# Reshaped lead-in of the first tile: fewer, larger work-ahead steps, regrouped field transposes and repeats, and a delayed store of the gathered rows

A Trainium2 kernel in raw Bass, reviewed for correctness before it was run.

## The reference

~~~python
import numpy as np
import jax
import jax.numpy as jnp
def _softmax(x, axis=-1):
    return jax.nn.softmax(x, axis=axis)
def _gelu(x):
    return jax.nn.gelu(x, approximate=True)
def _silu(x):
    return jax.nn.silu(x)
def _sigmoid(x):
    return jax.nn.sigmoid(x)
def _layernorm(x, axis=-1, eps=1e-05):
    m = jnp.mean(x, axis=axis, keepdims=True)
    v = jnp.var(x, axis=axis, keepdims=True)
    return (x - m) / jnp.sqrt(v + eps)
def _scatter_add(tgt, idx, src, axis=0):
    return tgt.at[idx].add(src)
def _segment_sum(src, seg, n):
    return jax.ops.segment_sum(src, seg, n)
kernel_name = 'mk_dlrm_tower_d1_rec_r8_39e909'
def setup_inputs(seed: int=0):
    np.random.seed(seed)
    _w = jnp.asarray
    def _rec_inputs():
        import jax
        import jax.numpy as jnp
        _tk = jax.random.key(seed)
        ids = jnp.stack([jax.random.randint(jax.random.fold_in(_tk, 200 + f), (1024,), 0, v, jnp.int32) for f, v in enumerate([125000, 1250, 1000, 1250, 12500, 1250, 12500, 12500, 1250, 1250, 1250, 12500, 12500, 12500, 1250, 12500, 12500, 1000, 1250, 1250, 1250, 1000, 1000, 1000, 1250, 1250, 1000, 1000, 1250, 1000, 1250, 1000, 1000])], axis=1)
        tbl_0 = 0.05 * jax.random.normal(jax.random.fold_in(_tk, 500 + 0), (125000, 128), jnp.float32)
        tbl_1 = 0.05 * jax.random.normal(jax.random.fold_in(_tk, 500 + 1), (1250, 128), jnp.float32)
        tbl_2 = 0.05 * jax.random.normal(jax.random.fold_in(_tk, 500 + 2), (1000, 128), jnp.float32)
        tbl_3 = 0.05 * jax.random.normal(jax.random.fold_in(_tk, 500 + 3), (1250, 128), jnp.float32)
        tbl_4 = 0.05 * jax.random.normal(jax.random.fold_in(_tk, 500 + 4), (12500, 128), jnp.float32)
        tbl_5 = 0.05 * jax.random.normal(jax.random.fold_in(_tk, 500 + 5), (1250, 128), jnp.float32)
        tbl_6 = 0.05 * jax.random.normal(jax.random.fold_in(_tk, 500 + 6), (12500, 128), jnp.float32)
        tbl_7 = 0.05 * jax.random.normal(jax.random.fold_in(_tk, 500 + 7), (12500, 128), jnp.float32)
        tbl_8 = 0.05 * jax.random.normal(jax.random.fold_in(_tk, 500 + 8), (1250, 128), jnp.float32)
        tbl_9 = 0.05 * jax.random.normal(jax.random.fold_in(_tk, 500 + 9), (1250, 128), jnp.float32)
        tbl_10 = 0.05 * jax.random.normal(jax.random.fold_in(_tk, 500 + 10), (1250, 128), jnp.float32)
        tbl_11 = 0.05 * jax.random.normal(jax.random.fold_in(_tk, 500 + 11), (12500, 128), jnp.float32)
        tbl_12 = 0.05 * jax.random.normal(jax.random.fold_in(_tk, 500 + 12), (12500, 128), jnp.float32)
        tbl_13 = 0.05 * jax.random.normal(jax.random.fold_in(_tk, 500 + 13), (12500, 128), jnp.float32)
        tbl_14 = 0.05 * jax.random.normal(jax.random.fold_in(_tk, 500 + 14), (1250, 128), jnp.float32)
        tbl_15 = 0.05 * jax.random.normal(jax.random.fold_in(_tk, 500 + 15), (12500, 128), jnp.float32)
        tbl_16 = 0.05 * jax.random.normal(jax.random.fold_in(_tk, 500 + 16), (12500, 128), jnp.float32)
        tbl_17 = 0.05 * jax.random.normal(jax.random.fold_in(_tk, 500 + 17), (1000, 128), jnp.float32)
        tbl_18 = 0.05 * jax.random.normal(jax.random.fold_in(_tk, 500 + 18), (1250, 128), jnp.float32)
        tbl_19 = 0.05 * jax.random.normal(jax.random.fold_in(_tk, 500 + 19), (1250, 128), jnp.float32)
        tbl_20 = 0.05 * jax.random.normal(jax.random.fold_in(_tk, 500 + 20), (1250, 128), jnp.float32)
        tbl_21 = 0.05 * jax.random.normal(jax.random.fold_in(_tk, 500 + 21), (1000, 128), jnp.float32)
        tbl_22 = 0.05 * jax.random.normal(jax.random.fold_in(_tk, 500 + 22), (1000, 128), jnp.float32)
        tbl_23 = 0.05 * jax.random.normal(jax.random.fold_in(_tk, 500 + 23), (1000, 128), jnp.float32)
        tbl_24 = 0.05 * jax.random.normal(jax.random.fold_in(_tk, 500 + 24), (1250, 128), jnp.float32)
        tbl_25 = 0.05 * jax.random.normal(jax.random.fold_in(_tk, 500 + 25), (1250, 128), jnp.float32)
        tbl_26 = 0.05 * jax.random.normal(jax.random.fold_in(_tk, 500 + 26), (1000, 128), jnp.float32)
        tbl_27 = 0.05 * jax.random.normal(jax.random.fold_in(_tk, 500 + 27), (1000, 128), jnp.float32)
        tbl_28 = 0.05 * jax.random.normal(jax.random.fold_in(_tk, 500 + 28), (1250, 128), jnp.float32)
        tbl_29 = 0.05 * jax.random.normal(jax.random.fold_in(_tk, 500 + 29), (1000, 128), jnp.float32)
        tbl_30 = 0.05 * jax.random.normal(jax.random.fold_in(_tk, 500 + 30), (1250, 128), jnp.float32)
        tbl_31 = 0.05 * jax.random.normal(jax.random.fold_in(_tk, 500 + 31), (1000, 128), jnp.float32)
        tbl_32 = 0.05 * jax.random.normal(jax.random.fold_in(_tk, 500 + 32), (1000, 128), jnp.float32)
        _rk = jax.random.fold_in(_tk, 7)
        r_gnn_feature = -0.00340659 + 1.00146 * jax.random.normal(jax.random.fold_in(_rk, 101), (1024, 128), jnp.float32)
        W_top1 = 0.051031 * jax.random.normal(jax.random.fold_in(_tk, 801), (384, 512), jnp.float32)
        W_top2 = 0.0441942 * jax.random.normal(jax.random.fold_in(_tk, 802), (512, 256), jnp.float32)
        W_top3 = 0.0625 * jax.random.normal(jax.random.fold_in(_tk, 803), (256, 1), jnp.float32)
        b_top1 = jnp.zeros((512,), jnp.float32)
        b_top2 = jnp.zeros((256,), jnp.float32)
        return (r_gnn_feature, ids, tbl_0, tbl_1, tbl_2, tbl_3, tbl_4, tbl_5, tbl_6, tbl_7, tbl_8, tbl_9, tbl_10, tbl_11, tbl_12, tbl_13, tbl_14, tbl_15, tbl_16, tbl_17, tbl_18, tbl_19, tbl_20, tbl_21, tbl_22, tbl_23, tbl_24, tbl_25, tbl_26, tbl_27, tbl_28, tbl_29, tbl_30, tbl_31, tbl_32, W_top1, b_top1, W_top2, b_top2, W_top3)
    r_gnn_feature, ids, tbl_0, tbl_1, tbl_2, tbl_3, tbl_4, tbl_5, tbl_6, tbl_7, tbl_8, tbl_9, tbl_10, tbl_11, tbl_12, tbl_13, tbl_14, tbl_15, tbl_16, tbl_17, tbl_18, tbl_19, tbl_20, tbl_21, tbl_22, tbl_23, tbl_24, tbl_25, tbl_26, tbl_27, tbl_28, tbl_29, tbl_30, tbl_31, tbl_32, W_top1, b_top1, W_top2, b_top2, W_top3 = _rec_inputs()
    def _L0_rec_setup():
        import jax, jax.numpy as jnp
        import numpy as np
        B, F, D, A = (1024, 33, 128, 128)
        key = jax.random.key(seed)
        k1, k2, k3, k4 = jax.random.split(key, 4)
        gnn_feature = jax.random.normal(k1, (B, A), dtype=jnp.float32)
        x = jax.random.normal(k2, (B, F, D), dtype=jnp.float32)
        lim = 1.0 / np.sqrt(D)
        attn_W = jax.random.uniform(k3, (A, D), minval=-lim, maxval=lim, dtype=jnp.float32)
        attn_b = jax.random.uniform(k4, (A,), minval=-lim, maxval=lim, dtype=jnp.float32)
        return {'gnn_feature': gnn_feature, 'x': x, 'attn_W': attn_W, 'attn_b': attn_b}
    _L0_rec_all = _L0_rec_setup()
    _L0_rec_in = {k: v for k, v in _L0_rec_all.items() if k in ('attn_W', 'attn_b')}
    del _L0_rec_all
    return {'r_gnn_feature': r_gnn_feature, 'ids': ids, 'tbl_0': tbl_0, 'tbl_1': tbl_1, 'tbl_2': tbl_2, 'tbl_3': tbl_3, 'tbl_4': tbl_4, 'tbl_5': tbl_5, 'tbl_6': tbl_6, 'tbl_7': tbl_7, 'tbl_8': tbl_8, 'tbl_9': tbl_9, 'tbl_10': tbl_10, 'tbl_11': tbl_11, 'tbl_12': tbl_12, 'tbl_13': tbl_13, 'tbl_14': tbl_14, 'tbl_15': tbl_15, 'tbl_16': tbl_16, 'tbl_17': tbl_17, 'tbl_18': tbl_18, 'tbl_19': tbl_19, 'tbl_20': tbl_20, 'tbl_21': tbl_21, 'tbl_22': tbl_22, 'tbl_23': tbl_23, 'tbl_24': tbl_24, 'tbl_25': tbl_25, 'tbl_26': tbl_26, 'tbl_27': tbl_27, 'tbl_28': tbl_28, 'tbl_29': tbl_29, 'tbl_30': tbl_30, 'tbl_31': tbl_31, 'tbl_32': tbl_32, 'W_top1': W_top1, 'b_top1': b_top1, 'W_top2': W_top2, 'b_top2': b_top2, 'W_top3': W_top3, 'L0_rec_attn_W': _L0_rec_in['attn_W'], 'L0_rec_attn_b': _L0_rec_in['attn_b']}
def reference(r_gnn_feature, ids, tbl_0, tbl_1, tbl_2, tbl_3, tbl_4, tbl_5, tbl_6, tbl_7, tbl_8, tbl_9, tbl_10, tbl_11, tbl_12, tbl_13, tbl_14, tbl_15, tbl_16, tbl_17, tbl_18, tbl_19, tbl_20, tbl_21, tbl_22, tbl_23, tbl_24, tbl_25, tbl_26, tbl_27, tbl_28, tbl_29, tbl_30, tbl_31, tbl_32, W_top1, b_top1, W_top2, b_top2, W_top3, L0_rec_attn_W, L0_rec_attn_b):
    import jax
    import jax.numpy as jnp
    def _L0_rec_ref(gnn_feature, x, attn_W, attn_b):
        import jax, jax.numpy as jnp
        import numpy as np
        B, F, D, A = (1024, 33, 128, 128)
        num_fields = x.shape[1]
        row, col = np.triu_indices(num_fields, k=1)
        inner = x[:, row] * x[:, col]
        fm = jax.nn.relu(jnp.einsum('bpd,ad->bpa', inner, attn_W) + attn_b)
        scores = jnp.einsum('ba,bpa->bp', gnn_feature, fm)
        attn = jax.nn.softmax(scores, axis=1)
        attn_output = jnp.einsum('bp,bpd->bd', attn, inner) * 100.0
        return jnp.concatenate([gnn_feature, attn_output], axis=1)
    e = jnp.stack([tbl_0[ids[:, 0]], tbl_1[ids[:, 1]], tbl_2[ids[:, 2]], tbl_3[ids[:, 3]], tbl_4[ids[:, 4]], tbl_5[ids[:, 5]], tbl_6[ids[:, 6]], tbl_7[ids[:, 7]], tbl_8[ids[:, 8]], tbl_9[ids[:, 9]], tbl_10[ids[:, 10]], tbl_11[ids[:, 11]], tbl_12[ids[:, 12]], tbl_13[ids[:, 13]], tbl_14[ids[:, 14]], tbl_15[ids[:, 15]], tbl_16[ids[:, 16]], tbl_17[ids[:, 17]], tbl_18[ids[:, 18]], tbl_19[ids[:, 19]], tbl_20[ids[:, 20]], tbl_21[ids[:, 21]], tbl_22[ids[:, 22]], tbl_23[ids[:, 23]], tbl_24[ids[:, 24]], tbl_25[ids[:, 25]], tbl_26[ids[:, 26]], tbl_27[ids[:, 27]], tbl_28[ids[:, 28]], tbl_29[ids[:, 29]], tbl_30[ids[:, 30]], tbl_31[ids[:, 31]], tbl_32[ids[:, 32]]], axis=1)
    z = _L0_rec_ref(r_gnn_feature, e, L0_rec_attn_W, L0_rec_attn_b)
    z = z.reshape(z.shape[0], -1)
    h = jnp.concatenate([z, r_gnn_feature], axis=1)
    h = jnp.maximum(h @ W_top1 + b_top1, 0.0)
    h = jnp.maximum(h @ W_top2 + b_top2, 0.0)
    y = h @ W_top3
    return y
_drawn_inputs = setup_inputs
def setup_inputs(seed=0):
    import zlib
    import numpy as np
    out = dict(_drawn_inputs(seed))
    spreads = {'b_top1': (0.0, 0.464), 'b_top2': (0.0, 0.1)}
    factors = {'tbl_0': 8.0,
     'tbl_1': 8.0,
     'tbl_2': 8.0,
     'tbl_3': 8.0,
     'tbl_4': 8.0,
     'tbl_5': 8.0,
     'tbl_6': 8.0,
     'tbl_7': 8.0,
     'tbl_8': 8.0,
     'tbl_9': 8.0,
     'tbl_10': 8.0,
     'tbl_11': 8.0,
     'tbl_12': 8.0,
     'tbl_13': 8.0,
     'tbl_14': 8.0,
     'tbl_15': 8.0,
     'tbl_16': 8.0,
     'tbl_17': 8.0,
     'tbl_18': 8.0,
     'tbl_19': 8.0,
     'tbl_20': 8.0,
     'tbl_21': 8.0,
     'tbl_22': 8.0,
     'tbl_23': 8.0,
     'tbl_24': 8.0,
     'tbl_25': 8.0,
     'tbl_26': 8.0,
     'tbl_27': 8.0,
     'tbl_28': 8.0,
     'tbl_29': 8.0,
     'tbl_30': 8.0,
     'tbl_31': 8.0,
     'tbl_32': 8.0,
     'L0_rec_attn_W': 8.0,
     'L0_rec_attn_b': 8.0}
    for name, (base, spread) in spreads.items():
        noise = np.random.default_rng([zlib.crc32(name.encode()), seed]).standard_normal(out[name].shape)
        drawn = base * np.exp(spread * noise) if base else spread * noise
        out[name] = jnp.asarray(drawn.astype(out[name].dtype))
    for name, factor in factors.items():
        out[name] = (out[name] * factor).astype(out[name].dtype)
    return out
~~~

## The kernel before

This version passed the check below.

~~~python
import concourse.bass as bass
from concourse import mybir
from contextlib import ExitStack
FP32 = mybir.dt.float32
FP32R = mybir.dt.float32r
I32 = mybir.dt.int32
ALU = mybir.AluOpType
ACT = mybir.ActivationFunctionType
AX = mybir.AxisListType
def afm_tower(nc, gnn, ids, tables, w1, b1, w2, b2, w3, attn_w, attn_b, out):
    P = 128
    B, D = gnn.shape
    F = len(tables)
    T = B // P
    K = (F - 1) // 2
    FX = F + K
    PAIRS = K * F
    HALF = PAIRS // 2
    GROUPS = 4
    STEPS = P // GROUPS
    ALL = T * STEPS
    COLS = GROUPS * PAIRS
    CHUNKS = 5
    SLOTS = CHUNKS
    WIDE, THIN = 424, 416
    EDGES = ([0, 424, 848, 1272, 1696, 2112], [0, 416, 840, 1264, 1688, 2112])
    assert EDGES[0][-1] == EDGES[1][-1] == COLS and ALL % 2 == 0
    AHEAD, AHEAD_SAMPLES = 8, 16
    BEGIN = -(P // AHEAD_SAMPLES)
    AHEAD_PAIRS = AHEAD * AHEAD
    NEAR = AHEAD * (F - AHEAD)
    LEFT = GROUPS * (PAIRS - AHEAD_PAIRS)
    assert 2 * AHEAD == K
    H1, H2 = w1.shape[1], w2.shape[1]
    M1, M2 = H1 // P, H2 // P
    FU = 8
    XJ = -(-F // FU)
    I = F - 1
    QS = P // I
    FJ = 4
    FN = STEPS // FJ
    NATIVE_2 = (2, 5, 8, 11, 14, 17)
    NATIVE = [2 if S % STEPS in NATIVE_2 else 1 for S in range(ALL)]
    NATIVE[0], NATIVE[1] = 3, 2
    FIRST = 0
    def edges(S):
        if S < 0:
            return list(range(0, AHEAD_SAMPLES * AHEAD_PAIRS + 1, 512))
        if S < STEPS:
            return list(range(0, LEFT + 1, LEFT // 4))
        return EDGES[S % 2]
    def chunks(S):
        return len(edges(S)) - 1
    SPLIT = max(edges(S)[-1] - edges(S)[NATIVE[S]] for S in range(ALL))
    INNER_BUFS, HI_BUFS, FM_BUFS = 4, 3, 3
    RING = 3
    FIELDS_AT = (7, 10, 13, 16)
    XT_AT = (18, 20, 22, 24, 26)
    FIRST_XT_AT = {-5: 2, -2: 3, -1: 4}
    FIRST_REPEAT_AT = {-7: 0, -6: 1}
    MLP_AT = (19, 21, 23)
    MAX_AT, EXP_AT, INV_AT, SCALE_AT, TURN_AT = 1, 2, 2, 3, 4
    PART_END = [STEPS * (t + 1) for t in range(T - 1)] + [ALL - FN, ALL]
    def part_at(S, after):
        return PART_END.index(S - after) if S - after in PART_END else None
    LAST_FIELDS_AT = (ALL - 3, ALL - 2)
    def jobs_of(S):
        t, s = divmod(S, STEPS)
        jobs = []
        if s in FIELDS_AT and t > 0:
            jobs.append(("fields", t - 1, FIELDS_AT.index(s)))
        if S in FIRST_XT_AT:
            jobs.append(("x_t", 0, FIRST_XT_AT[S]))
        if s in XT_AT and 0 < t + 1 < T:
            jobs.append(("x_t", t + 1, XT_AT.index(s)))
        if s in MLP_AT and t > 0:
            jobs.append(("mlp", t - 1, MLP_AT.index(s)))
        if S in LAST_FIELDS_AT:
            jobs.append(("fields", T - 1, LAST_FIELDS_AT.index(S)))
        return jobs
    CHUNK_LIST = [(S, c) for S in range(BEGIN, ALL) for c in range(chunks(S))]
    CHUNK_NO = {chunk: n for n, chunk in enumerate(CHUNK_LIST)}
    PAIR_OF = [CHUNK_LIST[n:n + 2] for n in range(0, len(CHUNK_LIST), 2)]
    def hidden_by(S):
        return CHUNK_NO[S, chunks(S) - 1] + 1
    def relus_by(S):
        return CHUNK_NO[S, chunks(S) - 1] // 2 + 1
    def pairs_of_steps(S):
        return (S - BEGIN) // 2
    units = [("x_t", 0, c) for c in range(2)]
    for S in range(BEGIN, ALL):
        units += [("hidden", n, 0) for n, pair in enumerate(PAIR_OF) if pair[0][0] == S] + jobs_of(S)
    units += [("fields", T - 1, c) for c in (2, 3)] + [("mlp", T - 1, n) for n in range(3)]
    place = {u: n for n, u in enumerate(units)}
    ctx = ExitStack()
    with ctx:
        def sb(name, shape, dt=FP32):
            return ctx.enter_context(nc.sbuf_tensor(name, shape, dt))
        def pb(name, shape):
            return ctx.enter_context(nc.psum_tensor(name, shape, FP32))
        def sem(name):
            return ctx.enter_context(nc.semaphore(name))
        ids_all = sb("ids_all", [P, T, F], I32)
        x_rows = sb("x_rows", [P, F, D])
        xt = sb("xt", [D, 2, P, FX])
        plain = sb("products", [D, INNER_BUFS, COLS])
        inner = nc.alloc_sbuf_tensor_at("low_parts", [D, INNER_BUFS, COLS], FP32R, offset=nc.sbuf_base - INNER_BUFS * COLS * 4)
        inner_hi = sb("inner_hi", [D, HI_BUFS, SPLIT], FP32R)
        fm = sb("fm", [P, FM_BUFS, COLS])
        GB = 34 * (STEPS // 2 - 1) + 34
        gnn_blocks = sb("gnn_blocks", [P, GROUPS, GB])
        x_fields = sb("x_fields", [P, 2, FN, D])
        exp_pairs = sb("exp_pairs", [P, F * FX])
        attn = sb("attn", [P, I, I])
        attn_turned = sb("attn_turned", [P, STEPS, I])
        attn_t = sb("attn_t", [P, 2, QS, FN, I])
        w1_sb = sb("w1_sb", [P, 2, H1])
        w2_sb = sb("w2_sb", [P, M1, H2])
        w3_sb = sb("w3_sb", [P, M2])
        b1_sb = sb("b1_sb", [P, M1])
        b2_sb = sb("b2_sb", [P, M2])
        attn_wt = sb("attn_wt", [D, P])
        attn_wt_hi = sb("attn_wt_hi", [D, P], FP32R)
        attn_wt_lo = sb("attn_wt_lo", [D, P], FP32R)
        attn_b_sb = sb("attn_b_sb", [P, 1])
        gnn_t = sb("gnn_t", [P, B])
        pooled = sb("pooled", [D, P])
        h1 = sb("h1", [P, M1, P])
        h2 = sb("h2", [P, M2, P])
        y_row = sb("y_row", [1, P])
        ident = sb("ident", [P, P])
        neg_max = sb("neg_max", [P, 1])
        exp_sum = sb("exp_sum", [P, 1])
        inv_sum = sb("inv_sum", [P, 1])
        gnn_rows = x_fields[:, 0, 0:T, :]
        attn_w_rows = x_fields[:, 1, 0, :]
        weighted = attn[:].rearrange("p a b -> p (a b)").rearrange("p (b f) -> p b f", f=I)
        weighted_tail = plain[:, 0, 0:QS * FN * I].rearrange("p (b f) -> p b f", f=I)
        ring = [pb(f"ring{i}", [P, 2, 512]) for i in range(RING)]
        scores = pb("scores", [P, 2, 512])
        scores_v = scores[:, :, 0:HALF]
        x_dram = nc.dram_tensor("x_dram", (B, F, D), FP32, kind="Internal").ap()
        s_ids = sem("ids_loaded")
        s_gather = [sem(f"rows_gathered{c}") for c in range(XJ)]
        s_store = sem("rows_stored")
        s_fields = [sem(f"fields_loaded{i}") for i in range(2)]
        s_small = sem("small_inputs_loaded")
        s_weights = sem("mlp_weights_loaded")
        s_const = sem("constants_made")
        s_zero = sem("zeros_made")
        s_setup_t = sem("setup_transposed")
        s_setup = sem("setup_copied")
        s_blocks = sem("gnn_blocks_written")
        s_inner = sem("inner_ready")
        s_hi = sem("inner_hi_ready")
        s_lo = sem("inner_lo_ready")
        s_hidden = sem("hidden_ready")
        s_fm = sem("fm_ready")
        s_red = sem("two_steps_reduced")
        s_max = sem("max_ready")
        s_exp = sem("exp_ready")
        s_inv = sem("softmax_chain")
        s_repeat = sem("fields_repeated")
        s_attn = sem("attn_scaled")
        s_spread = [sem(f"attn_t_written{i}") for i in range(2)]
        s_tail_high = sem("tail_attn_high_rows_turned")
        s_tail_attn = sem("tail_attn_t_written")
        s_fields_done = sem("fields_filled")
        s_half = sem("half_of_last_fields_filled")
        s_mlp_done = sem("mlp_filled")
        s_xt_done = sem("x_t_filled")
        s_mlp_out = sem("mlp_evacuated")
        s_xt_out = sem("x_t_evacuated")
        s_weighted = sem("weighted_ready")
        s_pooled = sem("pooled_summed")
        s_half_weighted = sem("half_of_last_weighted_ready")
        s_half_pooled = sem("half_of_last_pooled_summed")
        s_pooled100 = sem("pooled_scaled")
        s_out = sem("out_stored")
        def slot(unit):
            return ring[place[unit] % RING]
        def taken_out(unit):
            kind, a, b = unit
            if kind == "hidden":
                return s_fm, a + 1
            if kind == "fields":
                return s_weighted, FJ * a + b + 1
            if kind == "mlp":
                return s_mlp_out, 3 * a + b + 1
            return s_xt_out, XJ * a + b + 1
        def fields_in(c):
            return min(FU, F - FU * c)
        def split_steps(S):
            return S - FIRST + 1
        def native_cols(S):
            return edges(S)[NATIVE[S]] if S >= 0 else edges(S)[-1]
        def chunk_place(S, c):
            return divmod(CHUNK_NO[S, c], 2)
        block = ctx.enter_context(nc.Block())
        @block.sync
        def _(sp):
            def load_fields(t, c, dst, signal):
                for q in range(QS):
                    first = t * P + QS * FN * c + q
                    rows = x_dram[first:first + QS * (FN - 1) + 1:QS, 1:F, :]
                    sp.dma_start(dst[q * I:(q + 1) * I], rows.rearrange("n f d -> f n d")).then_inc(signal, 16)
            def spread_attn(c):
                for q in range(QS):
                    own = slice(q * I, (q + 1) * I)
                    sp.dma_start(attn_t[own, c % 2, q], attn_turned[own, c * FN:(c + 1) * FN, :])\
                        .then_inc(s_spread[c % 2], 16)
            def store_rows(t):
                for c in range(XJ):
                    sp.wait_ge(s_gather[c], 16 * fields_in(c) * (t + 1))
                sp.dma_start(x_dram[t * P:(t + 1) * P, :, :], x_rows[:]).then_inc(s_store, 16)
            sp.dma_start(ids_all[:], ids.rearrange("(t p) f -> p t f", p=P)).then_inc(s_ids, 16)
            sp.dma_start(attn_w_rows, attn_w).then_inc(s_small, 16)
            sp.dma_start(gnn_rows, gnn.rearrange("(t p) a -> p t a", p=P)).then_inc(s_small, 16)
            sp.dma_start(attn_b_sb[:], attn_b.rearrange("(a n) -> a n", n=1), allow_slow_non_contiguous=True).then_inc(s_small, 16)
            sp.dma_start(w1_sb[:], w1[0:2 * P, :].rearrange("(k p) n -> p k n", p=P)).then_inc(s_weights, 16)
            sp.dma_start(h1[:].rearrange("p m b -> p (m b)"), w1[2 * P:3 * P, :]).then_inc(s_weights, 16)
            sp.dma_start(w2_sb[:], w2.rearrange("(k p) n -> p k n", p=P)).then_inc(s_weights, 16)
            sp.dma_start(w3_sb[:], w3.rearrange("(k p) n -> p (k n)", p=P), allow_slow_non_contiguous=True).then_inc(s_weights, 16)
            sp.dma_start(b1_sb[:], b1.rearrange("(m p) -> p m", p=P), allow_slow_non_contiguous=True).then_inc(s_weights, 16)
            sp.dma_start(b2_sb[:], b2.rearrange("(m p) -> p m", p=P), allow_slow_non_contiguous=True).then_inc(s_weights, 16)
            store_rows(0)
            store_rows(1)
            sp.wait_ge(s_setup_t, 2)
            sp.wait_ge(s_store, 16)
            load_fields(0, 0, x_fields[:, 0], s_fields[0])
            load_fields(0, 1, x_fields[:, 1], s_fields[1])
            for t in range(T - 1):
                sp.wait_ge(s_inv, 3 * (t + 1))
                spread_attn(0)
                spread_attn(1)
                for c in (2, 3):
                    sp.wait_ge(s_fields_done, FJ * t + c - 1)
                    load_fields(t, c, x_fields[:, c % 2], s_fields[c % 2])
                    spread_attn(c)
                if t + 2 < T:
                    store_rows(t + 2)
                sp.wait_ge(s_store, 16 * (t + 2))
                for c in (0, 1):
                    sp.wait_ge(s_fields_done, FJ * t + c + 3)
                    load_fields(t + 1, c, x_fields[:, c], s_fields[c])
            sp.wait_ge(s_inv, 3 * T)
            spread_attn(0)
            spread_attn(1)
            sp.wait_ge(s_fields_done, FJ * (T - 1) + 1)
            load_fields(T - 1, 2, x_fields[:, 0], s_fields[0])
            spread_attn(2)
            sp.wait_ge(s_fields_done, FJ * (T - 1) + 2)
            load_fields(T - 1, 3, x_fields[:, 1], s_fields[1])
            sp.wait_ge(s_out, 16 * T)
        @block.gpsimd
        def _(pool):
            def gather(t):
                for c in range(XJ):
                    if t > 0:
                        pool.wait_ge(s_xt_done, XJ * (t - 1) + c + 1)
                        pool.wait_ge(s_store, 16 * t)
                    for f in range(FU * c, FU * c + fields_in(c)):
                        nc.gpsimd.indirect_dma_start(
                            out=x_rows[:, f, :], out_offset=None, in_=tables[f],
                            in_offset=bass.IndirectOffsetOnAxis(ap=ids_all[:, t, f:f + 1], axis=0),
                        ).then_inc(s_gather[c], 16)
            nc.gpsimd.memset(ident[:], 1.0).then_inc(s_const, 1)
            pool.wait_ge(s_const, 1)
            nc.gpsimd.affine_select(out=ident[:], in_=ident[:], compare_op=ALU.is_equal, fill=0.0, base=0,
                                    pattern=[[-1, P]], channel_multiplier=1).then_inc(s_const, 1)
            pool.wait_ge(s_const, 2)
            pool.wait_ge(s_ids, 16)
            for t in range(T):
                gather(t)
        @block.scalar
        def _(act):
            def relu(n):
                act.wait_ge(s_hidden, 2 * n + 2)
                for S, c in PAIR_OF[n]:
                    if c == 0 and S - FM_BUFS >= BEGIN:
                        act.wait_ge(s_red, pairs_of_steps(S - FM_BUFS) + 1)
                (S0, c0), (S1, c1) = PAIR_OF[n]
                wide = edges(S0)[c0 + 1] - edges(S0)[c0]
                at = [S0 % FM_BUFS * COLS + edges(S0)[c0], S1 % FM_BUFS * COLS + edges(S1)[c1]]
                first = fm[:, 0, 0:1]
                dst = bass.AP(tensor=first.tensor, offset=first.offset + at[0],
                              ap=[first.ap[0], [at[1] - at[0], 2], [1, wide]])
                nc.scalar.activation(dst, slot(("hidden", n, 0))[:, :, 0:wide], ACT.Relu,
                                     bias=attn_b_sb[:, 0:1]).then_inc(s_fm, 1)
            def round_inner(S):
                act.wait_ge(s_inner, S - BEGIN + 1)
                if S >= HI_BUFS:
                    act.wait_ge(s_hidden, hidden_by(S - HI_BUFS))
                at, end = native_cols(S), edges(S)[-1]
                nc.scalar.copy(inner_hi[:, S % HI_BUFS, 0:end - at], plain[:, S % INNER_BUFS, at:end]).then_inc(s_hi, 1)
            def exps(p):
                act.wait_ge(s_max, p + 1)
                first = exp_pairs[:, 1:2]
                dst = bass.AP(tensor=first.tensor, offset=first.offset,
                              ap=[first.ap[0], [K // 2, 2], [1, K // 2], [FX + 1, F]])
                nc.scalar.activation(dst, scores_v.rearrange("b h (k i) -> b h k i", i=F), ACT.Exp,
                                     bias=neg_max[:, 0:1], accum_out=exp_sum[:, 0:1]).then_inc(s_exp, 1)
            def scale_attn(p):
                act.wait_ge(s_inv, 3 * p + 1)
                if p > 0:
                    act.wait_ge(s_pooled, FJ * p if p < T else FJ * T - 2)
                rows = I if p < T else K
                src = exp_pairs[:].rearrange("b (i c) -> b i c", c=FX)[:, 0:rows, 1:F]
                nc.scalar.activation(attn[:, 0:rows, :], src, ACT.Copy, scale=inv_sum[:, 0:1]).then_inc(s_attn, 1)
            def repeat(t, c):
                act.wait_ge(s_xt_out, XJ * t + c + 1)
                x = xt[:, t % 2]
                nc.scalar.copy(x[:, :, F + FU * c:F + FU * c + FU], x[:, :, FU * c:FU * c + FU]).then_inc(s_repeat, 1)
            def evacuate_xt(t, c):
                act.wait_ge(s_xt_done, XJ * t + c + 1)
                if t > 1:
                    act.wait_ge(s_weighted, FJ * (t - 1))
                n = fields_in(c)
                h = -(-n // 4)
                src = slot(("x_t", t, c))[:, 0:h, 0:min(n, 4) * P].rearrange("p h (f b) -> p b (h f)", b=P)
                dst = xt[:, t % 2, :, FU * c:FU * c + n]
                nc.scalar.copy(dst, src).then_inc(s_xt_out, 1)
            def evacuate_mlp(t, n):
                act.wait_ge(s_mlp_done, 3 * t + n + 1)
                src = slot(("mlp", t, n))
                if n < 2:
                    m, b, h = ((M1, b1_sb, h1), (M2, b2_sb, h2))[n]
                    for i in range(m - 1):
                        nc.scalar.activation(h[:, i, :], src[:, 0, i * P:(i + 1) * P], ACT.Relu, bias=b[:, i:i + 1])
                    nc.scalar.activation(h[:, m - 1, :], src[:, 0, (m - 1) * P:m * P], ACT.Relu, bias=b[:, m - 1:m])\
                        .then_inc(s_mlp_out, 1)
                    return
                if t > 0:
                    act.wait_ge(s_out, 16 * t)
                nc.scalar.copy(y_row[:], src[0:1, 0, 0:P]).then_inc(s_mlp_out, 1)
                act.wait_ge(s_mlp_out, 3 * t + 3)
                act.dma_start(out[t * P:(t + 1) * P, :].rearrange("b n -> n b"), y_row[:]).then_inc(s_out, 16)
            act.wait_ge(s_small, 48)
            act.wait_ge(s_weights, 96)
            act.wait_ge(s_setup, 3)
            nc.scalar.copy(attn_wt_hi[:], attn_wt[:]).then_inc(s_setup, 1)
            for c in range(2):
                evacuate_xt(0, c)
            for S in range(BEGIN, ALL):
                t, s = divmod(S, STEPS)
                out_now = [n for n, pair in enumerate(PAIR_OF) if pair[1][0] == S]
                relu(out_now[0])
                if part_at(S, EXP_AT) is not None:
                    exps(part_at(S, EXP_AT))
                if 2 <= S + 2 < ALL:
                    round_inner(S + 2)
                if part_at(S, SCALE_AT) is not None:
                    scale_attn(part_at(S, SCALE_AT))
                for n in out_now[1:]:
                    relu(n)
                if S in FIRST_REPEAT_AT:
                    repeat(0, FIRST_REPEAT_AT[S])
                for kind, of, c in jobs_of(S):
                    if kind == "x_t":
                        evacuate_xt(of, c)
                    if kind == "mlp":
                        evacuate_mlp(of, c)
                if S == -1:
                    round_inner(0)
                    round_inner(1)
                if 0 < t + 1 < T and s - 1 in XT_AT[0:K // FU]:
                    repeat(t + 1, XT_AT.index(s - 1))
            exps(T)
            scale_attn(T)
            act.wait_ge(s_tail_high, 2)
            act.wait_ge(s_inv, 3 * (T + 1))
            act.wait_ge(s_fields_done, FJ * T - 2)
            for q in range(QS // 2):
                own = slice(q * I, (q + 1) * I)
                nc.scalar.copy(attn_t[own, (FJ - 1) % 2, q], attn_turned[own, (FJ - 1) * FN:, :]).then_inc(s_tail_attn, 1)
            for n in range(3):
                evacuate_mlp(T - 1, n)
        @block.vector
        def _(dve):
            def product(S):
                if S - INNER_BUFS >= BEGIN:
                    dve.wait_ge(s_hidden, hidden_by(S - INNER_BUFS))
                if S < 0:
                    pieces = [((S - BEGIN) * AHEAD_SAMPLES, AHEAD_SAMPLES, 0, AHEAD, 1, AHEAD)]
                elif S < STEPS:
                    pieces = [(GROUPS * S, GROUPS, AHEAD, F - AHEAD, 1, AHEAD), (GROUPS * S, GROUPS, 0, F, AHEAD + 1, K - AHEAD)]
                else:
                    pieces = [(GROUPS * (S % STEPS), GROUPS, 0, F, 1, K)]
                end = 0
                for sample, samples, field, fields, near, distances in pieces:
                    x = xt[:, S // STEPS % 2 if S >= 0 else 0, sample:sample + samples, :]
                    a, b = x[:, :, field:field + fields], x[:, :, field + near:field + near + fields]
                    a = bass.AP(tensor=a.tensor, offset=a.offset, ap=[a.ap[0], a.ap[1], [0, distances], a.ap[2]])
                    b = bass.AP(tensor=b.tensor, offset=b.offset, ap=[b.ap[0], b.ap[1], [1, distances], b.ap[2]])
                    begin, end = end, end + samples * distances * fields
                    dst = plain[:, S % INNER_BUFS, begin:end].rearrange("d (g k f) -> d g k f", g=samples, k=distances)
                    last = nc.vector.tensor_tensor(dst, a, b, ALU.mult)
                last.then_inc(s_inner, 1)
            def rest_of_inner(S):
                dve.wait_ge(s_hi, split_steps(S))
                at, end = native_cols(S), edges(S)[-1]
                nc.vector.tensor_tensor(inner[:, S % INNER_BUFS, at:end], plain[:, S % INNER_BUFS, at:end],
                                        inner_hi[:, S % HI_BUFS, 0:end - at].bitcast(FP32), ALU.subtract).then_inc(s_lo, 1)
            def gnn_block(t):
                g = gnn_t[:, t * P:(t + 1) * P].rearrange("a (s j) -> a j s", j=GROUPS)
                low = gnn_blocks[:, :, 0:34 * (STEPS // 2 - 1) + 1:34]
                high = gnn_blocks[:, :, 32:32 + 33 * (STEPS // 2 - 1) + 1:33]
                nc.vector.tensor_scalar(low, g[:, :, 0:STEPS // 2], 1.0, None, ALU.mult)
                src = bass.AP(tensor=g.tensor, offset=g[:, :, STEPS - 1:STEPS].offset,
                              ap=[g.ap[0], g.ap[1], [-g.ap[2][0], STEPS // 2]])
                nc.vector.tensor_scalar(high, src, 1.0, None, ALU.mult).then_inc(s_blocks, 1)
            def row_max(p):
                dve.wait_ge(s_red, pairs_of_steps(PART_END[p]))
                nc.vector.tensor_reduce(neg_max[:, 0:1], scores_v, AX.XY, ALU.max, negate=True).then_inc(s_max, 1)
            def invert_sum(p):
                dve.wait_ge(s_exp, p + 1)
                nc.vector.reciprocal(inv_sum[:, 0:1], exp_sum[:, 0:1]).then_inc(s_inv, 1)
            def add_far(p):
                dve.wait_ge(s_attn, p + 1)
                pairs = exp_pairs[:].rearrange("b (i c) -> b i c", c=FX)
                far = attn[:, 0:K, K:I]
                nc.vector.scalar_tensor_tensor(far, pairs[:, K + 1:F, F:FX].rearrange("b j i -> b i j"), inv_sum[:, 0:1],
                                               far, ALU.mult, ALU.add).then_inc(s_inv, 1)
                dve.wait_ge(s_inv, 3 * p + 2)
            def turn_attn(p):
                add_far(p)
                nc.vector.transpose(attn_turned[:].rearrange("p n i -> p i n"), attn[:]).then_inc(s_inv, 1)
            def turn_last_attn():
                turned = attn_turned[:].rearrange("p n i -> p i n")
                src = exp_pairs[:].rearrange("b (i c) -> b i c", c=FX)[:, K:I, 1:F]
                dve.wait_ge(s_inv, 3 * T + 1)
                nc.vector.tensor_scalar(attn[:, K:I, :], src, inv_sum[:, 0:1], None, ALU.mult).then_inc(s_tail_high, 1)
                dve.wait_ge(s_tail_high, 1)
                dve.wait_ge(s_spread[0], 16 * QS * (FJ // 2 * (T - 1) + 2))
                nc.vector.transpose(turned[:, K:I, :], attn[:, K:I, :]).then_inc(s_tail_high, 1)
                add_far(T)
                nc.vector.transpose(turned[:, 0:K, :], attn[:, 0:K, :]).then_inc(s_inv, 1)
            def weigh(t, c):
                dve.wait_ge(s_fields_done, FJ * t + c + 1)
                if c > 0:
                    dve.wait_ge(s_pooled, FJ * t + c)
                own = slice(QS * FN * c, QS * FN * (c + 1))
                y = slot(("fields", t, c))[:].rearrange("d h c -> d (h c)").rearrange("d (b f) -> d b f", f=I)
                dst = weighted if (t, c) != (T - 1, 2) else weighted_tail
                nc.vector.tensor_tensor(dst, y, xt[:, t % 2, own, 0:I], ALU.mult).then_inc(s_weighted, 1)
            def sum_weighted(t, c):
                own = slice(QS * FN * c, QS * FN * (c + 1))
                dve.wait_ge(s_weighted, FJ * t + c + 1)
                if c == 0 and t > 0:
                    dve.wait_ge(s_mlp_done, 3 * (t - 1) + 1)
                src = weighted if (t, c) != (T - 1, 2) else weighted_tail
                nc.vector.tensor_reduce(pooled[:, own], src, AX.X, ALU.add).then_inc(s_pooled, 1)
                if c == FJ - 1:
                    dve.wait_ge(s_pooled, FJ * (t + 1))
                    nc.vector.tensor_scalar(pooled[:], pooled[:], 100.0, None, ALU.mult).then_inc(s_pooled100, 1)
            def last_weighted_sum():
                first, half = P - QS * FN, QS * FN // 2
                y = slot(("fields", T - 1, FJ - 1))
                for h in range(2):
                    own = slice(first + h * half, first + (h + 1) * half)
                    part = weighted[:, h * half:(h + 1) * half, :]
                    if h == 0:
                        dve.wait_ge(s_half, 1)
                    else:
                        dve.wait_ge(s_fields_done, FJ * T)
                    nc.vector.tensor_tensor(part, y[:, h, :].rearrange("d (b f) -> d b f", f=I), xt[:, (T - 1) % 2, own, 0:I],
                                            ALU.mult).then_inc(s_half_weighted if h == 0 else s_weighted, 1)
                    if h == 0:
                        dve.wait_ge(s_half_weighted, 1)
                    else:
                        dve.wait_ge(s_weighted, FJ * T)
                    nc.vector.tensor_reduce(pooled[:, own], part, AX.X, ALU.add)\
                        .then_inc(s_half_pooled if h == 0 else s_pooled, 1)
                    if h == 0:
                        sum_weighted(T - 1, 2)
                dve.wait_ge(s_half_pooled, 1)
                dve.wait_ge(s_pooled, FJ * T)
                nc.vector.tensor_scalar(pooled[:], pooled[:], 100.0, None, ALU.mult).then_inc(s_pooled100, 1)
            nc.vector.memset(gnn_blocks[:], 0.0).then_inc(s_zero, 1)
            nc.vector.memset(exp_pairs[:], 0.0).then_inc(s_zero, 1)
            nc.vector.memset(attn_t[:], 0.0).then_inc(s_zero, 1)
            dve.wait_ge(s_setup_t, 1)
            nc.vector.tensor_copy(gnn_t[:].rearrange("a (h b) -> a h b", h=2), ring[0][:]).then_inc(s_setup, 1)
            dve.wait_ge(s_setup_t, 2)
            nc.vector.tensor_copy(attn_wt[:], ring[1][:, 0, 0:P]).then_inc(s_setup, 2)
            dve.wait_ge(s_setup, 4)
            nc.vector.tensor_tensor(attn_wt_lo[:], attn_wt[:], attn_wt_hi[:].bitcast(FP32), ALU.subtract).then_inc(s_setup, 1)
            dve.wait_ge(s_zero, 3)
            dve.wait_ge(s_weights, 96)
            nc.vector.tensor_tensor(w1_sb[:, 0, :], w1_sb[:, 0, :], h1[:].rearrange("p m b -> p (m b)"), ALU.add)\
                .then_inc(s_setup, 1)
            gnn_block(0)
            dve.wait_ge(s_xt_out, 2)
            for S in range(BEGIN, BEGIN + 3):
                product(S)
            for S in range(BEGIN, ALL):
                t, s = divmod(S, STEPS)
                if 0 <= S + 1 < ALL:
                    rest_of_inner(S + 1)
                weighs = [job for job in (jobs_of(S - 1) if S > 0 else []) if job[0] == "fields"]
                for _, of, c in weighs:
                    weigh(of, c)
                if part_at(S, TURN_AT) is not None:
                    turn_attn(part_at(S, TURN_AT))
                if S + 3 < ALL:
                    if (S + 3) % STEPS == 0:
                        dve.wait_ge(s_xt_out, XJ * (t + 2))
                        dve.wait_ge(s_repeat, K // FU * (t + 2))
                    product(S + 3)
                for _, of, c in weighs:
                    sum_weighted(of, c)
                if part_at(S, MAX_AT) is not None:
                    row_max(part_at(S, MAX_AT))
                if s == MAX_AT and t > 0:
                    gnn_block(t)
                if part_at(S, INV_AT) is not None:
                    invert_sum(part_at(S, INV_AT))
            row_max(T)
            invert_sum(T)
            turn_last_attn()
            dve.wait_ge(s_inv, 3 * (T + 1))
            dve.wait_ge(s_tail_high, 2)
            dve.wait_ge(s_fields_done, FJ * T - 2)
            for q in range(QS // 2, QS):
                own = slice(q * I, (q + 1) * I)
                nc.vector.tensor_copy(attn_t[own, (FJ - 1) % 2, q], attn_turned[own, (FJ - 1) * FN:, :]).then_inc(s_tail_attn, 1)
            weigh(T - 1, 2)
            last_weighted_sum()
        @block.tensor
        def _(pe):
            def claim(unit):
                n = place[unit] - RING
                if n >= 0:
                    pe.wait_ge(*taken_out(units[n]))
            def hidden(S):
                pe.wait_ge(s_inner, S - BEGIN + 1)
                for c in range(chunks(S)):
                    begin, end = edges(S)[c:c + 2]
                    n, h = chunk_place(S, c)
                    dst = slot(("hidden", n, 0))[:, h, 0:end - begin]
                    if h == 0:
                        claim(("hidden", n, 0))
                    if S < 0 or c < NATIVE[S]:
                        nc.tensor.matmul(dst, attn_wt[:], plain[:, S % INNER_BUFS, begin:end], start=True, stop=True)\
                            .then_inc(s_hidden, 1)
                        continue
                    if c == NATIVE[S]:
                        pe.wait_ge(s_lo, split_steps(S))
                    at = begin - native_cols(S)
                    hi, lo = inner_hi[:, S % HI_BUFS, at:at + end - begin], inner[:, S % INNER_BUFS, begin:end]
                    nc.tensor.matmul(dst, attn_wt_lo[:], hi, start=True, stop=False)
                    nc.tensor.matmul(dst, attn_wt_hi[:], lo, start=False, stop=False)
                    nc.tensor.matmul(dst, attn_wt_hi[:], hi, start=False, stop=True).then_inc(s_hidden, 1)
            def block_of(s, j):
                k = min(s, STEPS - 1 - s)
                at = 34 * k if s == k else 33 * k + 32
                return gnn_blocks[:, j, at - s:at - s + STEPS]
            def scores_of(S):
                near = [scores[I * j:I * j + I, 0, 0:HALF].rearrange("b (k f) -> b k f", f=F) for j in range(GROUPS)]
                if S < 0:
                    for i in range(AHEAD_SAMPLES):
                        step, j = divmod((S - BEGIN) * AHEAD_SAMPLES + i, GROUPS)
                        columns = fm[:, S % FM_BUFS, i * AHEAD_PAIRS:(i + 1) * AHEAD_PAIRS]
                        yield step, j, step == 0, near[j][:, :, 0:AHEAD], columns.rearrange("p (k f) -> p k f", f=AHEAD)
                    return
                s = S % STEPS
                for h in range(2):
                    for j in range(GROUPS):
                        if S < STEPS and h == 0:
                            columns = fm[:, S % FM_BUFS, j * NEAR:(j + 1) * NEAR]
                            yield s, j, False, near[j][:, :, AHEAD:F], columns.rearrange("p (k f) -> p k f", f=F - AHEAD)
                            continue
                        at = j * PAIRS + h * HALF if S >= STEPS else GROUPS * NEAR + j * HALF
                        yield s, j, s == 0, scores[I * j:I * j + I, h, 0:HALF], fm[:, S % FM_BUFS, at:at + HALF]
            def reduce_steps(S0, last_pair=False):
                t, s0 = divmod(S0, STEPS)
                if S0 in PART_END:
                    pe.wait_ge(s_exp, PART_END.index(S0) + 1)
                if S0 == BEGIN or s0 == 0:
                    pe.wait_ge(s_blocks, max(t, 0) + 1)
                pe.wait_ge(s_fm, relus_by(S0 if last_pair else S0 + 1))
                for S in (S0, S0 + 1):
                    if last_pair and S > S0:
                        pe.wait_ge(s_fm, relus_by(S))
                    for s, j, first, to, columns in scores_of(S):
                        last = nc.tensor.matmul(to, block_of(s, j), columns, start=first, stop=S % STEPS == STEPS - 1,
                                                skip_group_check=True)
                last.then_inc(s_red, 1)
            def transpose_x(t, c):
                pe.wait_ge(s_gather[c], 16 * fields_in(c) * (t + 1))
                claim(("x_t", t, c))
                to = slot(("x_t", t, c))
                for n in range(fields_in(c)):
                    last = nc.tensor.transpose(to[:, n // 4, n % 4 * P:(n % 4 + 1) * P], x_rows[:, FU * c + n, :], ident[:])
                last.then_inc(s_xt_done, 1)
            def fields(t, c):
                claim(("fields", t, c))
                bank = slot(("fields", t, c))
                own, x = attn_t[:, c % 2], x_fields[:, c % 2]
                pe.wait_ge(s_fields[c % 2], 16 * QS * (FJ // 2 * t + c // 2 + 1))
                if (t, c) != (T - 1, FJ - 1):
                    pe.wait_ge(s_spread[c % 2], 16 * QS * (FJ // 2 * t + c // 2 + 1))
                else:
                    pe.wait_ge(s_tail_attn, QS)
                for n in range(FN):
                    h, to = divmod(n * QS * I, 512)
                    last = nc.tensor.matmul(bank[:, h, to:to + QS * I], x[:, n, :], own[:, :, n, :], start=True, stop=True)
                    if (t, c) == (T - 1, FJ - 1) and n == FN // 2 - 1:
                        last.then_inc(s_half, 1)
                last.then_inc(s_fields_done, 1)
            def mlp(t, n):
                claim(("mlp", t, n))
                bank = slot(("mlp", t, n))
                if n == 0:
                    for m in range(M1):
                        nc.tensor.matmul(bank[:, 0, m * P:(m + 1) * P], w1_sb[:, 0, m * P:(m + 1) * P],
                                         gnn_t[:, t * P:(t + 1) * P], start=m == 0, stop=False, skip_group_check=True)
                    pe.wait_ge(s_pooled100, t + 1)
                    for m in range(M1):
                        last = nc.tensor.matmul(bank[:, 0, m * P:(m + 1) * P], w1_sb[:, 1, m * P:(m + 1) * P],
                                                pooled[:], start=False, stop=True, skip_group_check=True)
                if n == 1:
                    pe.wait_ge(s_mlp_out, 3 * t + 1)
                    for m in range(M2):
                        for k in range(M1):
                            last = nc.tensor.matmul(bank[:, 0, m * P:(m + 1) * P], w2_sb[:, k, m * P:(m + 1) * P], h1[:, k, :],
                                                    start=k == 0, stop=k == M1 - 1)
                if n == 2:
                    pe.wait_ge(s_mlp_out, 3 * t + 2)
                    for k in range(M2):
                        last = nc.tensor.matmul(bank[0:1, 0, 0:P], w3_sb[:, k:k + 1], h2[:, k, :],
                                                start=k == 0, stop=k == M2 - 1)
                last.then_inc(s_mlp_done, 1)
            def keep_clock(n):
                for _ in range(n):
                    nc.tensor.matmul(scores[:, 0, 0:HALF], attn_wt[:], fm[:, 0, 0:HALF], start=True, stop=True)
            pe.wait_ge(s_const, 2)
            pe.wait_ge(s_small, 48)
            for i in range(T):
                last = nc.tensor.transpose(ring[0][:, i // 4, i % 4 * P:(i % 4 + 1) * P], gnn_rows[:, i, :], ident[:])
            last.then_inc(s_setup_t, 1)
            nc.tensor.transpose(ring[1][:, 0, 0:P], attn_w_rows, ident[:]).then_inc(s_setup_t, 1)
            pe.wait_ge(s_setup, 6)
            pe.wait_ge(s_weights, 96)
            for c in range(2):
                transpose_x(0, c)
            pe.wait_ge(s_zero, 3)
            for S in range(BEGIN, ALL):
                hidden(S)
                for kind, of, c in jobs_of(S):
                    if kind == "fields":
                        fields(of, c)
                    if kind == "x_t":
                        transpose_x(of, c)
                    if kind == "mlp":
                        mlp(of, c)
                if S >= BEGIN + 2 and S % 2 == 0:
                    reduce_steps(S - 2)
            reduce_steps(ALL - 2, True)
            fields(T - 1, 2)
            pe.wait_ge(s_exp, T + 1)
            keep_clock(6)
            fields(T - 1, 3)
            keep_clock(4)
            for n in range(3):
                mlp(T - 1, n)
                if n < 2:
                    keep_clock(3)
def kernel(**inputs):
    import numpy as _np
    import concourse.bacc as _bacc
    from concourse import mybir as _mybir
    from concourse.bass_utils import run_bass_kernel_spmd as _run
    nc = _bacc.Bacc("TRN2", target_bir_lowering=False, num_devices=1)
    arrays = {}
    def given(name):
        a = _np.ascontiguousarray(inputs[name])
        arrays[f"in_{name}"] = a
        return nc.dram_tensor(f"in_{name}", a.shape, _mybir.dt.from_np(a.dtype), kind="ExternalInput").ap()
    fields = inputs["ids"].shape[1]
    args = [given("r_gnn_feature"), given("ids"), [given(f"tbl_{f}") for f in range(fields)]]
    args += [given(n) for n in ("W_top1", "b_top1", "W_top2", "b_top2", "W_top3", "L0_rec_attn_W", "L0_rec_attn_b")]
    out = nc.dram_tensor("out_y", (inputs["ids"].shape[0], 1), FP32, kind="ExternalOutput").ap()
    afm_tower(nc, *args, out)
    r = _run(nc, [arrays], core_ids=[0])
    return r.results[0]["out_y"]
~~~

## The change

The lead-in that multiplies field pairs before all of tile 0 has been gathered shrinks from eight steps of 16 samples to two steps of 32. It now covers only the first half of the tile, so steps from `SHORT` onward use the full 2112-column layout. The three remaining transposes of tile 0 move together into step -1, and the repeats into steps -2 and -1. The stores of gathered rows wait until the second main step's hidden matmuls are done.

~~~diff
--- before.py
+++ after.py
@@ -24,10 +24,11 @@
     SLOTS = CHUNKS
     WIDE, THIN = 424, 416
     EDGES = ([0, 424, 848, 1272, 1696, 2112], [0, 416, 840, 1264, 1688, 2112])
     assert EDGES[0][-1] == EDGES[1][-1] == COLS and ALL % 2 == 0
-    AHEAD, AHEAD_SAMPLES = 8, 16
-    BEGIN = -(P // AHEAD_SAMPLES)
+    AHEAD, AHEAD_SAMPLES = 8, 32
+    BEGIN = -2
+    SHORT = -BEGIN * AHEAD_SAMPLES // GROUPS
     AHEAD_PAIRS = AHEAD * AHEAD
     NEAR = AHEAD * (F - AHEAD)
     LEFT = GROUPS * (PAIRS - AHEAD_PAIRS)
     assert 2 * AHEAD == K
@@ -45,9 +46,9 @@
     FIRST = 0
     def edges(S):
         if S < 0:
             return list(range(0, AHEAD_SAMPLES * AHEAD_PAIRS + 1, 512))
-        if S < STEPS:
+        if S < SHORT:
             return list(range(0, LEFT + 1, LEFT // 4))
         return EDGES[S % 2]
     def chunks(S):
         return len(edges(S)) - 1
@@ -55,11 +56,11 @@
     INNER_BUFS, HI_BUFS, FM_BUFS = 4, 3, 3
     RING = 3
     FIELDS_AT = (7, 10, 13, 16)
     XT_AT = (18, 20, 22, 24, 26)
-    FIRST_XT_AT = {-5: 2, -2: 3, -1: 4}
-    FIRST_REPEAT_AT = {-7: 0, -6: 1}
+    FIRST_REPEAT_AT = {-2: 0, -1: 1}
     MLP_AT = (19, 21, 23)
+    QUIET = 2
     MAX_AT, EXP_AT, INV_AT, SCALE_AT, TURN_AT = 1, 2, 2, 3, 4
     PART_END = [STEPS * (t + 1) for t in range(T - 1)] + [ALL - FN, ALL]
     def part_at(S, after):
         return PART_END.index(S - after) if S - after in PART_END else None
@@ -68,10 +69,10 @@
         t, s = divmod(S, STEPS)
         jobs = []
         if s in FIELDS_AT and t > 0:
             jobs.append(("fields", t - 1, FIELDS_AT.index(s)))
-        if S in FIRST_XT_AT:
-            jobs.append(("x_t", 0, FIRST_XT_AT[S]))
+        if S == -1:
+            jobs += [("x_t", 0, c) for c in range(2, XJ)]
         if s in XT_AT and 0 < t + 1 < T:
             jobs.append(("x_t", t + 1, XT_AT.index(s)))
         if s in MLP_AT and t > 0:
             jobs.append(("mlp", t - 1, MLP_AT.index(s)))
@@ -222,8 +223,9 @@
             sp.dma_start(w2_sb[:], w2.rearrange("(k p) n -> p k n", p=P)).then_inc(s_weights, 16)
             sp.dma_start(w3_sb[:], w3.rearrange("(k p) n -> p (k n)", p=P), allow_slow_non_contiguous=True).then_inc(s_weights, 16)
             sp.dma_start(b1_sb[:], b1.rearrange("(m p) -> p m", p=P), allow_slow_non_contiguous=True).then_inc(s_weights, 16)
             sp.dma_start(b2_sb[:], b2.rearrange("(m p) -> p m", p=P), allow_slow_non_contiguous=True).then_inc(s_weights, 16)
+            sp.wait_ge(s_hidden, hidden_by(QUIET - 1))
             store_rows(0)
             store_rows(1)
             sp.wait_ge(s_setup_t, 2)
             sp.wait_ge(s_store, 16)
@@ -381,9 +383,9 @@
                 if S - INNER_BUFS >= BEGIN:
                     dve.wait_ge(s_hidden, hidden_by(S - INNER_BUFS))
                 if S < 0:
                     pieces = [((S - BEGIN) * AHEAD_SAMPLES, AHEAD_SAMPLES, 0, AHEAD, 1, AHEAD)]
-                elif S < STEPS:
+                elif S < SHORT:
                     pieces = [(GROUPS * S, GROUPS, AHEAD, F - AHEAD, 1, AHEAD), (GROUPS * S, GROUPS, 0, F, AHEAD + 1, K - AHEAD)]
                 else:
                     pieces = [(GROUPS * (S % STEPS), GROUPS, 0, F, 1, K)]
                 end = 0
@@ -490,10 +492,10 @@
             nc.vector.tensor_tensor(w1_sb[:, 0, :], w1_sb[:, 0, :], h1[:].rearrange("p m b -> p (m b)"), ALU.add)\
                 .then_inc(s_setup, 1)
             gnn_block(0)
             dve.wait_ge(s_xt_out, 2)
-            for S in range(BEGIN, BEGIN + 3):
-                product(S)
+            product(-2)
+            product(-1)
             for S in range(BEGIN, ALL):
                 t, s = divmod(S, STEPS)
                 if 0 <= S + 1 < ALL:
                     rest_of_inner(S + 1)
@@ -565,13 +567,13 @@
                     return
                 s = S % STEPS
                 for h in range(2):
                     for j in range(GROUPS):
-                        if S < STEPS and h == 0:
+                        if S < SHORT and h == 0:
                             columns = fm[:, S % FM_BUFS, j * NEAR:(j + 1) * NEAR]
                             yield s, j, False, near[j][:, :, AHEAD:F], columns.rearrange("p (k f) -> p k f", f=F - AHEAD)
                             continue
-                        at = j * PAIRS + h * HALF if S >= STEPS else GROUPS * NEAR + j * HALF
+                        at = j * PAIRS + h * HALF if S >= SHORT else GROUPS * NEAR + j * HALF
                         yield s, j, s == 0, scores[I * j:I * j + I, h, 0:HALF], fm[:, S % FM_BUFS, at:at + HALF]
             def reduce_steps(S0, last_pair=False):
                 t, s0 = divmod(S0, STEPS)
                 if S0 in PART_END:
~~~

## The check

The check is the build for the chip, then a run in the instruction-level simulator with its race detector on. The run must end, and the outputs must be finite and agree with the reference within bounds. The ways it can end:

A. it passes
B. a data race: two accesses to the same memory (SBUF, PSUM or DRAM) that nothing orders, a PSUM bank conflict among them
C. a semaphore race: a wait that different increments can meet, or an increment or clear that is not ordered with a wait and can change what the wait sees
D. deadlock or hang: instructions wait on each other for ever, whether the build finds the cycle, the simulator stops, or the run times out
E. NaN or inf turns up in an output or on the way
F. wrong values: finite, but they differ from the reference by more than the check allows
G. a read of memory that was never written or still holds another tile's data, or an access out of bounds
H. the build refuses the kernel: no space, an operand or instruction that the hardware rules do not allow, or a check of the builder such as low-precision accumulation
I. the chip stops the program with an error

## The review, before the run

**Constants.** `BEGIN` = -2, `SHORT` = 2·32/4 = 16, `AHEAD_PAIRS` = 64, `NEAR` = 200, `LEFT` = 1856. Lead-in edges are 0, 512, …, 2048, giving 4 chunks per step. Steps 0–15 have 4 chunks of 464; from step 16 on there are 5.

**Checked and found safe**
- Chunk pairing: 8 + 64 = 72 chunks come before step 16. Pairs therefore start even there, and each pair has equal widths (424/424, 416/416).
- `fm` and `plain` slots: 2048 and 1856 columns fit in 2112. Python's modulo gives slots 1, 2, 0 and 2, 3, 0.
- `SPLIT` stays 1696.
- Ring: the order is x_t 0–1, hidden pairs 0–3, x_t 2–4. The claims of the last three are met by `s_fm` 2, 3 and 4, which ACT reaches before it evacuates them.
- `relu` at step 1 waits for `s_red` ≥ 1. That comes from `reduce_steps(-2)` at PE step 0, which needs `s_fm` ≥ 4. There is no cycle.
- Scores: lead-in samples 0–63 map to steps 0–15. `first` is set only at step 0 in bank 0 and at `s == 0` in bank 1. The `S < SHORT` offsets match the product layout.
- SP: `hidden_by(QUIET - 1)` = 16, and no product that `hidden(1)` needs depends on the store.

**The least trusted place: the DVE prologue against its loop.** The loop is unchanged. It starts at `for S in range(BEGIN, ALL)` and issues `product(S + 3)`. Before the change, three products were issued first (-8, -7, -6) and the loop continued at -5. Now the prologue is `product(-2)` and `product(-1)`, and the first trip, S = -2, issues `product(1)`. No line issues `product(0)`.

The guard for tile 0 disappears too. `if (S + 3) % STEPS == 0` used to fire at S = -3, with `s_xt_out` ≥ 5 and `s_repeat` ≥ 2. The loop now starts at -2, so its first firing is at S = 29, for tile 1.

**What `product(1)` reads.** Its only possible wait is on `S - INNER_BUFS >= BEGIN`. That is -3 ≥ -2, which is false, so it waits for nothing. The only earlier wait on `xt` is `dve.wait_ge(s_xt_out, 2)`, which covers fields 0–15.
- The first piece takes a = fields 8–32 and b = fields 9–40.
- The second piece reads up to field 48.
- Fields 16–32 are written by `evacuate_xt(0, 2..4)`, which ACT does at step -1.
- Fields 33–48 are written by `repeat(0, 0)` and `repeat(0, 1)`, at steps -2 and -1 after relus.

**Timing.** DVE goes straight from `product(-1)` to `product(1)`. By the Trainium skill's VectorE page, a 2048-element fp32 `tensor_tensor` takes about 2.3 µs. ACT's first `repeat` comes after `relu(0)` and `relu(1)`, which need four 512-column fp32 matmuls to finish. PE transposes groups 2–4 only after `hidden(-1)`. Fields 16 and above are therefore certainly unwritten when `product(1)` runs, and simulated SBUF there holds its NaN fill.

**Later consequences of the same slip**
- `repeat` and `evacuate_xt` write what `product(1)` reads, with no ordering between them. This is a real DVE/ACT race, but the conflicting write comes after the bad read.
- `hidden(0)` and `round_inner(0)` wait for `s_inner` ≥ 3, which `product(1)` satisfies. They then read `plain` slot 0, which is first written by `product(4)`.
- Only 2 + 255 = 257 increments of `s_inner` exist, while `hidden(255)` needs 258. A run that got that far would hang.

The earliest event is a Vector read of `xt` bytes never written. It could be reported as a NaN on the way, or the race detector could be what speaks first.

Chances: A 1%, B 27%, C 2%, D 10%, E 15%, F 1%, G 43%, H 1%, I 0%.

Forecast: G.

## The result

The version read memory that it had not written, or went out of bounds.

~~~text
RuntimeError: Attempt to read data for sbuf tensor xt (id: 8) accessed memory that's partially uninitialized
~~~

## The repair

A later version passed the same check. Against the failing version:

~~~diff
--- before.py
+++ after.py
@@ -495,6 +495,9 @@
             dve.wait_ge(s_xt_out, 2)
             product(-2)
             product(-1)
+            dve.wait_ge(s_xt_out, XJ)
+            dve.wait_ge(s_repeat, K // FU)
+            product(0)
             for S in range(BEGIN, ALL):
                 t, s = divmod(S, STEPS)
                 if 0 <= S + 1 < ALL:
~~~

## Why

**The lines at fault.** The shortened prologue of the Vector stream no longer matches its loop, which the change left alone. The new prologue reads:

`product(-2)`
`product(-1)`
`for S in range(BEGIN, ALL):`

The loop body still issues `product(S + 3)`. With `BEGIN` = -2 its first trip issues `product(1)`, so no line issues `product(0)`.

In the passing version the prologue issued products -8, -7 and -6, and the loop went on from -5. A lookahead of three needs three products before the loop. The new prologue has only two.

**The guard went with it.** The test `if (S + 3) % STEPS == 0:` used to hold at S = -3, where t = -1. It made the Vector engine wait for `s_xt_out` ≥ 5 and `s_repeat` ≥ 2 before `product(0)`, and so before every later product of tile 0. A loop that starts at -2 never visits S = -3. The test first holds at S = 29, for tile 1.

**How the message arises.** Before `product(1)` the only wait on `xt` is `dve.wait_ge(s_xt_out, 2)`, which covers field groups 0 and 1, that is fields 0–15.
- Inside `product(1)`, `S - INNER_BUFS >= BEGIN` is -3 ≥ -2, which is false, so nothing more is waited for.
- At S = -2 `rest_of_inner`, `weigh` and `turn_attn` are all skipped as well. `product(1)` therefore follows `product(-1)` directly.
- `product(1)` takes the `S < SHORT` branch. Its first piece reads fields 8–32 and 9–40, and its second reads up to field 48.
- Fields 16–32 are written by `evacuate_xt(0, 2..4)` on ACT at step -1. PE transposes those groups only after `hidden(-1)`, which itself waits for `product(-1)`.
- Fields 33–48 are written by the two `repeat` calls, which stand behind relus in ACT's order.

So the first piece of `product(1)` reads a range of `xt` in which fields 8–15 are written and fields 16–32 are not. That fits "partially uninitialized". The message names the tensor and not the instruction, but the lead-in products stay within fields 0–15, and each `repeat` waits for the group it copies.

**What the missing product would have done next (not run).** `hidden(0)` and `round_inner(0)` wait for `s_inner` ≥ 3, which `product(1)` would supply. They would then read slot 0 of `plain`, which nothing has written. Only 2 + 255 = 257 increments of `s_inner` exist, while `hidden(255)` waits for 258.

**The repair.** All three added lines belong to the fault.
- `dve.wait_ge(s_xt_out, XJ)` and `dve.wait_ge(s_repeat, K // FU)` restore the guard with the values 5 and 2. Vector program order carries it to all later products of tile 0.
- `product(0)` restores the third product, fills slot 0 of `plain` and brings `s_inner` to 258.

The waits cannot deadlock. On ACT, both repeats and all evacuations of tile 0 stand before `round_inner(0)`, the first ACT instruction that needs `product(0)`. On PE, the three transposes stand before `hidden(0)`.

This is a cure. By the code, the waits alone would remove the reported read but leave the unwritten slot and the missing increment, and `product(0)` alone would still read unwritten fields. Neither half was run by itself.

The other edits, namely `SHORT`, the lead-in edges, the jobs at step -1, the repeat schedule and the delayed row stores, stay unchanged in the version that passed. None of them needed a change.

## On a chip

Yes, by the code, though nothing was run on a chip: `product(1)` would use whatever those bytes of `xt` held, and step 0 would use whatever slot 0 of `plain` held. If execution got that far, `round_inner(255)` would wait for an `s_inner` value of 258 that only 257 increments can reach, an unsatisfiable wait of the kind that the Trainium skill's page "Debugging Trainium Hangs" lists as a cause of hangs.

## The review in hindsight

The review named the cause and the letter. The deciding step was to list the products actually issued: "No line issues `product(0)`." It then evaluated the guard at the new start of the loop and found its first firing at S = 29. Working out the fields that `product(1)` reads, against the fields 0–15 covered by `s_xt_out` ≥ 2, turned a missing call into a read of unwritten bytes of `xt`, the tensor in the message.

The choice between an unwritten read and a race rested partly on instruction times. The dependency chain gives a firmer footing: fields 16–32 cannot be transposed before `hidden(-1)`, which waits for `product(-1)`. At the moment the Vector engine is free to start `product(1)`, PE still has matmuls and transposes ahead of any such write. The chance left on a race was reasonable, since the same missing wait also leaves that write unordered with the read.

## What to carry to other kernels

When a software-pipelined loop gets a new start or a shorter prologue, list the items that the prologue and the loop issue and check that every index appears exactly once. Then re-evaluate each wait that hangs on a particular trip, such as `(S + 3) % STEPS == 0`: if the loop no longer visits that trip, the wait is gone without any line of it having changed. Compare the total of increments with the largest wait value, because a skipped item also shifts every later count by one.
